# A change to a kernel

A Trainium2 kernel in raw Bass. Each change is traced through the code before it is run; then its result is given, and at the end why.

## The inputs

The reference program's inputs, by name, type and shape:

~~~text
x: float32 [1, 128, 256]
ctx_1024: float32 [1, 12544, 256]
mask_BxSxS2_bf0: bool [1, 128, 12544]
L0_xattn_Wq: float32 [256, 256]
L0_xattn_bq: float32 [256]
L0_xattn_Wk: float32 [256, 256]
L0_xattn_bk: float32 [256]
L0_xattn_Wv: float32 [256, 256]
L0_xattn_bv: float32 [256]
L0_attn_Wqvk: float32 [256, 768]
L0_attn_Wo: float32 [256, 256]
L0_ffn_w_gate: float32 [768, 256]
L0_ffn_w_up: float32 [768, 256]
L0_ffn_w_down: float32 [256, 768]
~~~

## The kernel

This version passes the check below. Parts that the changes do not touch are left out, as marked.

~~~python
import concourse.bass as bass
from concourse import mybir
from contextlib import ExitStack
H = 16
HD = 16
D = H * HD
Q = 128
SK = 12544
F = 768
P = 128
DC = D // P
KT = SK // P
T = 7
NB = KT // T
BK = T * P
HK = BK // 2
HT = H // DC
PR = H // 2
SLOTS = 3
STRIDE = SLOTS + 1
SR = 96
VW = HD + 1
TILE_ROWS = P // 4
PAIR_ROWS = P // 2
MAX_ROWS = (32, 96)
NG = H // 2
PIECES = 4
UP = (6, 8)
GROUPS = [range(g + w * UP[0], g + UP[0] + w * UP[1]) for g in range(0, T * PR, sum(UP)) for w in range(2)]
UNITS = len(GROUPS)
SLOTS_P = 4
V_TILES = [range(t, min(t + 2, T)) for t in range(0, T, 2)]
NV = len(V_TILES)
PROJECTIONS = (("k", 0, 0), None, ("v", 0), None, ("k", 0, 1), None, ("v", 1), None,
               ("k", 1, 0), None, ("v", 2), None, ("k", 1, 1), None, ("v", 3), None)
ROOT_GUESS = 1597463007.0
LEAST = -3.0e38
MAGIC = 12582912.0
EPS = 1e-5
BIG = -float(2 ** 60)
BLOCK = 32
FT = F // P
FH = F // 2
LAG = NG // 2
PREPARE_SLOT = 9
WARM_FIRST = 9
WARM_OPEN = 2
WARM_FOLD = 23
WARM_PASS = 5
WARM_SELF = (0, 0, 0, 1)
WARM = (14, 10, 8, 10, 14, 18, 6, 2)
def perceiver_layer(nc: bass.Bass, x_d, ctx_d, maskn_d, maskt_d, wqn_d, wqr_d, bqn_d, bqr_d, wk_d, bk_d, wv_d, bv_d,
                    wqvk_d, wo_d, wgate_d, wup_d, wdown_d, eye_d, headmask_d, pairmask_d, causal_d, out_d):
    f32, f32r, bf16 = mybir.dt.float32, mybir.dt.float32r, mybir.dt.bfloat16
    i32, u8 = mybir.dt.int32, mybir.dt.uint8
    ALU, ACT, AX = mybir.AluOpType, mybir.ActivationFunctionType, mybir.AxisListType
    k_hi_d = nc.dram_tensor("k_hi_scratch", [NB, DC, P, BK], f32, kind="Internal").ap()
    k_lo_d = nc.dram_tensor("k_lo_scratch", [NB, DC, P, BK], f32, kind="Internal").ap()
    v_d = nc.dram_tensor("v_scratch", [NB, P, T * H * VW], f32, kind="Internal").ap()
    with ExitStack() as stack_of_contexts:
        enter = stack_of_contexts.enter_context
        def sb(name, shape, dt=f32):
            return enter(nc.sbuf_tensor(name, shape, dt))
        def sem(name):
            return enter(nc.semaphore(name))
# ... lines 66 to 71 left out
        WN = 3 * DC * F
# ... lines 73 to 80 left out
        middle = sb("middle", [P, 4 * 8 * Q])
# ... lines 82 to 98 left out
        eye = sb("eye", [P, P])
# ... lines 100 to 111 left out
        x2 = sb("x2", [P, D])
        x3 = sb("x3", [P, D])
        xn = sb("xn", [P, D])
        xt = sb("xt", [P, DC, Q])
        block_max = sb("block_max", [P, H, 4])
        row_max, run_max = block_max[:, :, 2], block_max[:, :, 3]
        peak = sb("peak", [P, 2])
        stats = sb("stats", [P, 24])
        small = sb("small", [P, 16])
        parity_mask = sb("parity_mask", [P, 2])
        magic = sb("magic", [P, 3])
# ... lines 123 to 127 left out
        ps_a = enter(nc.psum_tensor("ps_a", [P, 7, 512], f32))
        ps_k = enter(nc.psum_tensor("ps_k", [P, 512], f32))
        ps_v = ps_a[:, 6, :]
        UNIT_BANK = (0, UP[0] // 2)
        attended = ps_k[:, :]
        ps_x = ps_a[:, 4, :]
        flipped_banks = (ps_a[:, 4, :], ps_a[:, 5, :], ps_v, ps_k[:, :])
        turn_banks = (ps_v, ps_a[:, 5, :], ps_k[:, :], ps_a[:, 0, :])
        wk_in, wv_in, w_high, eyes_set = sem("wk_in"), sem("wv_in"), sem("w_high"), sem("eyes_set")
        x_in, eye_in, wqn_in, bq_in, masks_in, rows_in = (
            sem(n) for n in ("x_in", "eye_in", "wqn_in", "bq_in", "masks_in", "rows_in"))
# ... lines 139 to 163 left out
        normed, transposed, transposed_copied = sem("normed"), sem("transposed"), sem("transposed_copied")
# ... lines 165 to 172 left out
        variance_ready, root_ready = sem("variance_ready"), sem("root_ready")
        wv_ready, wv_turned, wv_copied, wo_done = sem("wv_ready"), sem("wv_turned"), sem("wv_copied"), sem("wo_done")
        peak_ready, peak_spread = sem("peak_ready"), sem("peak_spread")
        ffn_projected, gate_ready, sig_ready = sem("ffn_projected"), sem("gate_ready"), sem("sig_ready")
        up_scale_ready, up_shifted, up_clipped, up_unshifted, both_scales_ready, up_scaled = (
            sem(n) for n in ("up_scale_ready", "up_shifted", "up_clipped", "up_unshifted", "both_scales_ready", "up_scaled"))
        o_ready, o_turned, o0_copied, o1_copied, down_done, result_ready = (
            sem(n) for n in ("o_ready", "o_turned", "o0_copied", "o1_copied", "down_done", "result_ready"))
        dve_steps = sem("dve_steps")
        s_probs_t = middle[:, H * Q:2 * H * Q].rearrange("p (j n q) -> p j n q", j=4, n=4)
        w_blocks = w_raw.rearrange("p (n b) -> p n b", b=BLOCK)
        ffn_wt = w_raw[:, DC * F:].rearrange("p (w c o) -> p w c o", w=2, c=DC)
        eye_4 = down_w[:, 0:STRIDE * P]
        down_wt = down_w[:, :].rearrange("p (t o) -> p t o", t=FT)
# ... lines 187 to 190 left out
        up_q, gate_q = late[:, 0:F], late[:, F:2 * F]
        sig = late[:, 2 * F:3 * F]
        qr = v_in[:, 0:PR * Q].rearrange("p (a q) -> p a q", a=PR)
        qh = v_in[:, PR * Q:2 * PR * Q].rearrange("p (a q) -> p a q", a=PR)
        hidden = late[:, 3 * F:4 * F]
        hidden_t = middle[:, 0:F].rearrange("p (t q) -> p t q", t=FT)
        def first_piece(tile, n):
            c, half = n % 2, slice(n // 2 * HK, (n // 2 + 1) * HK)
            return tile[:, c, half]
        def group_heads(u):
            m, e, n = u // 4, u // 2 % 2, u % 2
            rows = ((2, 3), (0, 1)) if n == 0 else ((0, 1), (2, 3))
            return [[(j, m * HT + 2 * j + e) for j in part] for part in rows]
        def copied_rows(u):
            return running[:, 2 * (u ^ 1):2 * (u ^ 1) + 2, :]
        def pair_scores(u, w):
            bank = w * (2 + 2 * (u % 2))
            return ps_a[:, bank:bank + 2, 0:HK]
        def cell(u, k, ab):
            if UP[u % 2] == 8:
                return 2 * ab + k // 4, k % 4
            if ab == 0:
                return (1, k) if k < 2 else (0, k - 2)
            return (2, k) if k < 4 else (1, k - 2)
        def max_rows(ab, part):
            row, a = MAX_ROWS[ab], part * PR // 2
            return (q_stack[row:row + 1, a:a + PR // 2, ab, :],
                    ps_a[row:row + 1, 3 + 2 * part:5 + 2 * part, :].rearrange("p n (a b q) -> p (n a) b q", a=2, b=2)[:, :, ab, :])
        def scored_in(slot):
            u = slot // 2
            return (1, u + LAG) if u < LAG else (0, u - LAG)
        block = enter(nc.Block())
        @block.sync
        def _(sp):
            sp.dma_start(x0[:], x_d).then_inc(x_in, 16)
            sp.dma_start(eye[:], eye_d).then_inc(eye_in, 16)
            sp.dma_start(w_kv[:, 0:DC * D], wk_d.rearrange("p c n -> p (c n)")).then_inc(wk_in, 16)
            for n in range(2):
                half = slice(n * HK, (n + 1) * HK)
                sp.dma_start(ctx_t.rearrange("p (c k) -> p c k", c=DC)[:, :, half], ctx_d[0][:, :, half]).then_inc(first_in[n], 16)
            sp.dma_start(w_kv[:, DC * D:], wv_d.rearrange("p c n -> p (c n)")).then_inc(wv_in, 16)
            sp.dma_start(wqn[:], wqn_d).then_inc(wqn_in, 16)
# ... lines 233 to 248 left out
            def load(s, par):
                sp.wait_ge(ctx_split, (s - 1) * PIECES)
                sp.dma_start(ctx_bufs[par], ctx_d[s]).then_inc(ctx_in[par], 16)
            def store_keys(s, par, m):
                sp.wait_ge(hi_ready, (s * DC + m + 1) * 2)
                sp.dma_start(k_hi_d[s, m], k_hi[:, par, m, :].bitcast(f32)).then_inc(hi_stored[par][m], 16)
                sp.wait_ge(lo_ready, (s * DC + m + 1) * 2)
                sp.dma_start(k_lo_d[s, m], k_lo[:, m, :].bitcast(f32)).then_inc(lo_stored[m], 16)
            def store_values(s, par):
                sp.wait_ge(v_evacuated, s * NV + NV)
                sp.dma_start(v_d[s], v_new[:, par].rearrange("p t h w -> p (t h w)")).then_inc(v_stored[par], 16)
# ... lines 260 to 266 left out
            def load_keys(b, par):
                for m in range(DC):
                    for slot in range(1, STRIDE):
                        src = (k_lo_d if slot == 2 else k_hi_d)[b, m]
                        sp.dma_start(k_stack[slot::STRIDE, par, m * PR // 2:(m + 1) * PR // 2, :].bitcast(f32),
                                     src.rearrange("(p r) k -> r p k", r=2 * HD)).then_inc(stack_in[par], 16)
            def load_values(b, par):
                sp.dma_start(v_in[:, par * T * H * VW:(par + 1) * T * H * VW], v_d[b]).then_inc(v_back[par], 16)
            def wait_keys_stored(b):
                for m in range(DC):
                    sp.wait_ge(hi_stored[b][m], 16)
                    sp.wait_ge(lo_stored[m], 16 * (b + 1))
# ... lines 279 to 322 left out
            def split_context(s, par, first):
                for n in range(PIECES):
                    pool.wait_ge(ctx_hi_ready, s * PIECES + n + 1)
                    if not first:
                        pool.wait_ge(run_taken, (s - 2) * NG + LAG + 2 * n)
                    c, half = n // 2, slice(n % 2 * HK, (n % 2 + 1) * HK)
                    nc.gpsimd.tensor_tensor(ctx_lo[:, par, c, half], ctx_bufs[par][:, c * BK:(c + 1) * BK][:, half],
                                            ctx_hi[:, par, c, half].bitcast(f32), ALU.subtract).then_inc(ctx_split, 1)
            def load_rows(s, par, first):
                if not first:
                    pool.wait_ge(mask_in[par], (s - par) * 8)
                    pool.wait_ge(max_scored, (s - 1) * NG)
                pool.dma_start(mask_b[:, par, :], maskn_d[s].bitcast(u8)).then_inc(mask_in[par], 16)
            def spread_queries(ab):
                nc.gpsimd.tensor_scalar(q_stack[:, :, ab, :], qr, row_mask[:, ab:ab + 1], 1.0, ALU.mult,
                                        ALU.mult).then_inc(q_spread, 1)
                nc.gpsimd.tensor_scalar(qh, qr, row_mask[:, 2 + ab:3 + ab], 1.0, ALU.mult, ALU.mult).then_inc(q_spread, 1)
                pool.wait_ge(q_spread, 4 * ab + 1)
                nc.gpsimd.tensor_scalar(q_stack[:, :, ab, :], q_stack[:, :, ab, :].bitcast(f32), row_mask[:, 4:5], 1.0,
                                        ALU.mult, ALU.mult).then_inc(q_spread, 1)
                pool.wait_ge(q_spread, 4 * ab + 3)
                nc.gpsimd.tensor_tensor(q_stack[:, :, ab, :], q_stack[:, :, ab, :].bitcast(f32), qh,
                                        ALU.add).then_inc(q_spread, 1)
                pool.wait_ge(q_spread, 4 * ab + 4)
# ... lines 347 to 381 left out
        def _(act):
            def high_piece(s, par, n):
                c, half = n // 2, slice(n % 2 * HK, (n % 2 + 1) * HK)
                act.wait_ge(ctx_in[par], s * 8 + par * 8)
                nc.scalar.copy(ctx_hi[:, par, c, half], ctx_bufs[par][:, c * BK:(c + 1) * BK][:, half]).then_inc(ctx_hi_ready, 1)
            def root(nth):
                act.wait_ge(variance_ready, nth)
                nc.scalar.activation(small[:, 2:3], stats[:, 9:10], ACT.Sqrt, bias=magic[:, 2:3]).then_inc(root_ready, 1)
            def high_weights(part, arrived):
                act.wait_ge(arrived, 16)
                nc.scalar.copy(w_hi[:, part].rearrange("p c n -> p (c n)"),
                               w_kv[:, part * DC * D:(part + 1) * DC * D]).then_inc(w_high, 1)
            act.wait_ge(consts_set, 6)
            nc.scalar.activation(stats[:, 20:21], magic[:, 0:1], ACT.Sqrt)
            act.wait_ge(eye_in, 16)
            nc.scalar.copy(eye_4.rearrange("p (n s) -> p n s", s=STRIDE),
                           eye[:, :].unsqueeze(2).to_broadcast([P, P, STRIDE])).then_inc(eye_spread, 1)
            root(1)
            high_weights(0, wk_in)
            for n in range(PIECES):
                act.wait_ge(first_in[n // 2], 16)
                nc.scalar.copy(first_piece(ctx_hi[:, 0], n), first_piece(ctx_bufs[0].rearrange("p (c k) -> p c k", c=DC), n)
# ... lines 404 to 406 left out
            def evacuate_keys(s, par, m, n, first):
                act.wait_ge(k_projected, (s * DC + m) * 2 + n + 1)
                if not first and n == 0:
                    act.wait_ge(hi_stored[par][m], (s - par) * 8)
                nc.scalar.activation(k_hi[:, par, m, n * HK:(n + 1) * HK], ps_k[:, 0:HK], ACT.Identity,
                                     bias=bk[:, m:m + 1]).then_inc(hi_ready, 1)
            def evacuate_values(s, par, k):
                act.wait_ge(v_projected, s * NV + k + 1)
                tiles = V_TILES[k]
                nc.scalar.copy(v_new[:, par, tiles[0]:tiles[-1] + 1, :, 0:HD],
                               ps_v[:, 0:len(tiles) * D].rearrange("p (t h d) -> p t h d", t=len(tiles), h=H)
                               ).then_inc(v_evacuated, 1)
            def copy_scores(s, u):
                act.wait_ge(max_scored, s * NG + u + 1)
                if isinstance(s, int) and s == 0:
                    nc.scalar.copy(copied_rows(u), pair_scores(u, 0)).then_inc(run_taken, 1)
                else:
                    act.wait_ge(run_taken, s * NG + u - 1)
                    nc.scalar.copy(staged[:, u % 2], pair_scores(u, 0)).then_inc(max_copied, 1)
            def evacuate(s, par, first=False, ahead=2):
                if not (isinstance(s, int) and s < 2):
                    act.wait_ge(max_scored, (s - 1) * NG)
                    act.wait_ge(v_stored[par], (s - par) * 8)
                for slot, work in enumerate(PROJECTIONS):
                    if first and slot == PREPARE_SLOT:
                        act.wait_ge(causal_in, 16)
                        nc.scalar.copy(causal_b[:], causal[:]).then_inc(eyes_set, 1)
                    if slot % 2:
                        continue
# ... lines 436 to 478 left out
            for part in range(2):
                act.wait_ge(max_rows_ready, 2 * part + 2)
                nc.scalar.mul(*max_rows(0, part), 1.0).then_inc(first_rows_set, 1)
            for par in range(2):
                act.wait_ge(v_stored[par], 16 * NB // 2)
            with act.Fori(0, NB // 2) as i:
                for u in range(2 * UNITS):
# ... lines 486 to 489 left out
                    nc.scalar.activation(probs[u % SLOTS_P][:, 0:width],
                                         ps_a[:, UNIT_BANK[u % 2]:UNIT_BANK[u % 2] + UP[u % 2] // 2, :].rearrange("p a n -> p (a n)"),
                                         ACT.Exp).then_inc(exp_done, 1)
            nc.scalar.activation(stats[:, 20:21], magic[:, 0:1], ACT.Sqrt)
            root(2)
            nc.scalar.activation(stats[:, 21:22], magic[:, 1:2], ACT.Exp)
            act.wait_ge(k2_projected, 1)
            nc.scalar.copy(k2_t.rearrange("p m k -> p (m k)"), ps_v[:, 0:D]).then_inc(k2_copied, 1)
            act.wait_ge(v2_projected, 1)
            nc.scalar.copy(v2_sb[:, :, 0:HD], ps_a[:, 5, 0:D].rearrange("p (h d) -> p h d", h=H)).then_inc(v2_copied, 1)
            for j in range(4):
                act.wait_ge(self_lowered, j + 1)
                nc.scalar.activation(s_probs_t[:, j].rearrange("p n q -> p (n q)"), flipped_banks[j], ACT.Exp,
                                     scale=1.0 / D ** 0.5).then_inc(self_exp, 1)
            nc.scalar.activation(stats[:, 22:23], magic[:, 0:1], ACT.Sqrt)
            root(3)
            nc.scalar.activation(stats[:, 23:24], magic[:, 0:1], ACT.Sigmoid)
            act.wait_ge(gate_ready, 1)
            nc.scalar.activation(sig, gate_q, ACT.Sigmoid, scale=65536.0).then_inc(sig_ready, 1)
            act.wait_ge(up_scale_ready, 1)
            nc.scalar.activation(up_q.rearrange("p (n f) -> p n f", n=2), ps_a[:, 0:2, 0:FH], ACT.Identity,
                                 bias=magic[:, 0:1], scale=small[:, 13:14]).then_inc(up_shifted, 1)
            act.wait_ge(up_clipped, 1)
            nc.scalar.activation(up_q, up_q, ACT.Identity, bias=magic[:, 1:2]).then_inc(up_unshifted, 1)
            act.wait_ge(up_unshifted, 1)
            act.wait_ge(both_scales_ready, 1)
            nc.scalar.activation(up_q, up_q, ACT.Copy, scale=small[:, 14:15]).then_inc(up_scaled, 1)
            act.wait_ge(o_turned, 1)
            nc.scalar.activation(hidden_t[:, 0:3, :].rearrange("p t q -> p (t q)"), turn_banks[0][:, 0:3 * Q],
                                 ACT.Identity, bias=magic[:, 1:2]).then_inc(o0_copied, 1)
            act.wait_ge(result_ready, 1)
            act.dma_start(out_d, x3[:]).then_inc(out_stored, 16)
        @block.vector
        def _(dve):
            steps = [0]
            def link(instruction):
                steps[0] += 1
                instruction.then_inc(dve_steps, 1)
                dve.wait_ge(dve_steps, steps[0])
            def layernorm_by_root(nth, src):
                link(nc.vector.bn_stats(stats[:, 0:6], src))
                nc.vector.bn_aggr(stats[:, 8:10], stats[:, 0:6]).then_inc(variance_ready, 1)
                dve.wait_ge(variance_ready, nth)
                nc.vector.tensor_scalar(small[:, 1:2], stats[:, 9:10], EPS, -0.5, ALU.add, ALU.mult)
                dve.wait_ge(root_ready, nth)
                link(nc.vector.reciprocal(small[:, 3:4], small[:, 2:3]))
                link(nc.vector.tensor_scalar(small[:, 6:7], small[:, 3:4], small[:, 3:4], small[:, 1:2], ALU.mult, ALU.mult))
                link(nc.vector.tensor_scalar(small[:, 5:6], small[:, 6:7], 1.5, small[:, 3:4], ALU.add, ALU.mult))
                return nc.vector.tensor_scalar(xn[:], src, stats[:, 8:9], small[:, 5:6], ALU.subtract, ALU.mult)
            def copy_turned(nth, psum):
                dve.wait_ge(transposed, nth)
                nc.vector.tensor_copy(xt[:, :, :].rearrange("p c q -> p (c q)"), psum).then_inc(transposed_copied, 1)
            nc.vector.memset(row_mask[:], 0.0).then_inc(row_mask_clear, 1)
            dve.wait_ge(x_in, 16)
            layernorm_by_root(1, x0[:]).then_inc(normed, 1)
            copy_turned(1, ps_a[:, 0, 0:D])
            def low_piece(n):
                dve.wait_ge(ctx_hi_ready, n + 1)
                nc.vector.tensor_tensor(first_piece(ctx_lo[:, 0], n), first_piece(ctx_bufs[0].rearrange("p (c k) -> p c k", c=DC), n),
                                        first_piece(ctx_hi[:, 0], n).bitcast(f32), ALU.subtract).then_inc(ctx_split, 1)
            def low_weights(part):
                dve.wait_ge(w_high, part + 1)
                nc.vector.tensor_tensor(w_lo[:, part].rearrange("p c n -> p (c n)"), w_kv[:, part * DC * D:(part + 1) * DC * D],
                                        w_hi[:, part].rearrange("p c n -> p (c n)").bitcast(f32),
                                        ALU.subtract).then_inc(w_split, 1)
            low_piece(0)
            low_piece(1)
# ... lines 557 to 559 left out
            def low_keys(s, par, m, n):
                half = slice(n * HK, (n + 1) * HK)
                dve.wait_ge(hi_ready, (s * DC + m) * 2 + n + 1)
                if n == 0 and not (isinstance(s, int) and s == 0):
                    dve.wait_ge(lo_stored[m], s * 16)
                nc.vector.scalar_tensor_tensor(k_lo[:, m, half], ps_k[:, 0:HK], bk[:, m:m + 1],
                                               k_hi[:, par, m, half].bitcast(f32), ALU.add,
                                               ALU.subtract).then_inc(lo_ready, 1)
# ... lines 568 to 577 left out
            def ask_flag(n):
                dve.wait_ge(mask_all_in[n], 16)
                nc.vector.tensor_reduce(flag_f[:, n:n + 1], mask_all[:, n * SK // 8:(n + 1) * SK // 8], AX.X,
                                        ALU.max).then_inc(flag_asked, 1)
# ... lines 582 to 590 left out
            def maximum(s, par, u):
                known = isinstance(s, int)
                dve.wait_ge(max_scored, s * NG + u + 1)
                nc.vector.tensor_reduce(block_max[:, 2 * u:2 * u + 2, par], pair_scores(u, 1), AX.X, ALU.max).then_inc(max_taken, 1)
                if not (known and s == 0):
                    if u % LAG == 0:
                        dve.wait_ge(run_taken, (s - 1) * NG + LAG + u)
                    dve.wait_ge(max_copied, (s - 1) * NG + u + 1)
                    nc.vector.tensor_tensor(copied_rows(u), copied_rows(u), staged[:, u % 2], ALU.max).then_inc(run_taken, 1)
            def fold_block_maxima(s, par):
                dve.wait_ge(max_taken, s * NG + NG)
                dve.wait_ge(row_max_ready, s + 1)
                nc.vector.tensor_tensor(row_max, row_max, block_max[:, :, par], ALU.max).then_inc(row_max_ready, 1)
            def step(s, par, slots=range(0, H, 2)):
                for slot in slots:
                    work = PROJECTIONS[slot]
                    if work[0] == "k":
                        low_keys(s, par, work[1], work[2])
                    of_last, u = scored_in(slot)
                    maximum(s - of_last, (1 - par) if of_last else par, u)
                    if u == NG - 1:
                        fold_block_maxima(s - 1, 1 - par)
# ... lines 613 to 663 left out
            nc.vector.tensor_tensor(q2_split.rearrange("p e m q -> p e (m q)"),
                                    ps_a[:, 4, 0:D].unsqueeze(1).to_broadcast([P, 2, D]),
                                    parity_mask[:, :].unsqueeze(2).to_broadcast([P, 2, D]), ALU.mult).then_inc(q2_copied, 1)
            for j in range(4):
                dve.wait_ge(self_scored, 1)
                nc.vector.tensor_reduce(self_max[:, 4 * j:4 * j + 4], ps_a[:, j, :].rearrange("p (n k) -> p n k", n=4),
                                        AX.X, ALU.max, negate=True).then_inc(self_max_ready, 1)
            for half in range(2):
                dve.wait_ge(self_attended, half + 1)
                nc.vector.tensor_copy(sums_sb[:, half * D:(half + 1) * D], ps_a[:, half, half * D:(half + 1) * D]
                                      ).then_inc(self_copied, 1)
# ... lines 675 to 683 left out
            dve.wait_ge(wv_turned, 1)
            nc.vector.tensor_copy(xt[:, :, :].rearrange("p c q -> p (c q)"), ps_k[:, 0:D]).then_inc(wv_copied, 1)
            dve.wait_ge(wo_done, 1)
            link(nc.vector.tensor_tensor(x2[:], ps_x[:, 0:D], x1[:], ALU.add))
            def ask_peak(views):
                for n, view in enumerate(views):
                    last = nc.vector.tensor_reduce(peak[:, n:n + 1], view, AX.X, ALU.max, apply_absolute_value=True)
                last.then_inc(peak_ready, 1)
            def scales(nth, count, at):
                dve.wait_ge(peak_spread, nth)
                link(nc.vector.tensor_reduce(small[:, at:at + 1], ps_x[:, 0:count * P], AX.X, ALU.max))
                link(nc.vector.tensor_scalar(small[:, at:at + 1], small[:, at:at + 1], 1.0 / 32767.0, 1e-12,
                                             ALU.mult, ALU.max))
                return nc.vector.reciprocal(small[:, at + 1:at + 2], small[:, at:at + 1])
            def round_up_to_magic(dst, src, at):
                link(nc.vector.tensor_scalar(dst, src, small[:, at + 1:at + 2], MAGIC, ALU.mult, ALU.add))
                return nc.vector.tensor_scalar(dst, dst, MAGIC + 32767.0, MAGIC - 32768.0, ALU.min, ALU.max)
            link(layernorm_by_root(3, x2[:]))
            ask_peak([xn[:]])
            link(scales(1, 1, 8))
            round_up_to_magic(xn[:], xn[:], 8).then_inc(normed, 1)
            dve.wait_ge(transposed, 3)
            nc.vector.tensor_scalar(xt[:, :, :].rearrange("p c q -> p (c q)"), ps_k[:, 0:D], MAGIC, small[:, 8:9],
                                    ALU.subtract, ALU.mult).then_inc(transposed_copied, 1)
            up_ps, gate_ps = ps_a[:, 0:2, 0:FH], ps_a[:, 2:4, 0:FH]
            for n in range(2):
                dve.wait_ge(ffn_projected, n + 1)
                last = nc.vector.tensor_reduce(peak[:, n:n + 1], gate_ps[:, n, :], AX.X, ALU.max, apply_absolute_value=True)
            last.then_inc(peak_ready, 1)
            link(scales(2, 2, 8))
            link(nc.vector.tensor_scalar(small[:, 10:11], small[:, 8:9], 1.0 / 65536.0, None, ALU.mult))
            link(round_up_to_magic(gate_q.rearrange("p (n f) -> p n f", n=2), gate_ps, 8))
            nc.vector.tensor_scalar(gate_q, gate_q, MAGIC, small[:, 10:11], ALU.subtract, ALU.mult).then_inc(gate_ready, 1)
            dve.wait_ge(ffn_projected, 4)
            ask_peak([up_ps[:, n, :] for n in range(2)])
            dve.wait_ge(sig_ready, 1)
            link(nc.vector.tensor_scalar(sig, sig, 65536.0, MAGIC, ALU.mult, ALU.add))
            scales(3, 2, 12).then_inc(up_scale_ready, 1)
            link(nc.vector.tensor_scalar(sig, sig, MAGIC + 65535.0, MAGIC, ALU.min, ALU.subtract))
            link(nc.vector.scalar_tensor_tensor(hidden, sig, 0.0, gate_q, ALU.max, ALU.mult))
            ask_peak([hidden])
            dve.wait_ge(up_shifted, 1)
            nc.vector.tensor_scalar(up_q, up_q, MAGIC + 32767.0, MAGIC - 32768.0, ALU.min, ALU.max).then_inc(up_clipped, 1)
            link(scales(4, 1, 8))
            nc.vector.tensor_scalar(small[:, 14:15], small[:, 8:9], small[:, 12:13], None, ALU.mult).then_inc(both_scales_ready, 1)
            link(round_up_to_magic(hidden, hidden, 8))
            dve.wait_ge(up_scaled, 1)
            link(nc.vector.scalar_tensor_tensor(hidden, hidden, MAGIC, up_q, ALU.subtract, ALU.mult))
            ask_peak([hidden])
            link(scales(5, 1, 8))
            for n in range(2):
                half = hidden[:, n * FH:(n + 1) * FH]
                round_up_to_magic(half, half, 8).then_inc(o_ready, 1)
            dve.wait_ge(o_turned, 2)
            nc.vector.tensor_scalar(hidden_t[:, 3:6, :].rearrange("p t q -> p (t q)"), turn_banks[1][:, 0:3 * Q],
                                    MAGIC, None, ALU.subtract).then_inc(o1_copied, 1)
            dve.wait_ge(down_done, 1)
            nc.vector.scalar_tensor_tensor(x3[:], ps_k[:, 0:D], small[:, 8:9], x2[:], ALU.mult, ALU.add).then_inc(result_ready, 1)
        @block.tensor
        def _(pe):
            part_pairs = ((w_hi, ctx_hi), (w_hi, ctx_lo), (w_lo, ctx_hi))
            terms = [(w, part, c) for w, part in part_pairs for c in range(DC)]
            def project_keys(s, par, m, n):
                very_first = isinstance(s, int) and s == 0 and m == 0 and n == 0
                if not very_first:
                    pe.wait_ge(lo_ready, (s * DC + m) * 2 + n)
                for k, (w, part, c) in enumerate(terms):
                    if very_first:
                        pe.wait_ge((ctx_hi_ready, ctx_split, w_split)[k // DC], c + 1 if k < 2 * DC else 1)
                    last = nc.tensor.matmul(ps_k[:, 0:HK], w[:, 0, c, m * P:(m + 1) * P],
                                            part[:, par, c, n * HK:(n + 1) * HK], start=(k == 0), stop=(k == len(terms) - 1))
                last.then_inc(k_projected, 1)
            def project_values(s, par, k):
                if not (isinstance(s, int) and s == 0 and k == 0):
                    pe.wait_ge(v_evacuated, s * NV + k)
                for n, t in enumerate(V_TILES[k]):
                    for j, (w, part, c) in enumerate(terms):
                        last = nc.tensor.matmul(ps_v[:, n * D:(n + 1) * D], part[:, par, c, t * P:(t + 1) * P],
                                                w[:, 1, c, :], start=(j == 0), stop=(j == len(terms) - 1))
                last.then_inc(v_projected, 1)
            def project(s, par, slot):
                work = PROJECTIONS[slot]
                if work is None:
                    return
                if work[0] == "k":
                    project_keys(s, par, *work[1:])
                else:
                    project_values(s, par, work[1])
# ... lines 772 to 799 left out
            def keep_clock(bank, count):
                for _ in range(count):
                    nc.tensor.matmul(bank, zeros_b[:, 0:P], zeros_b[:], start=True, stop=True)
# ... lines 803 to 841 left out
                def slots(s, par, which):
                    for slot in which:
                        project(s, par, slot)
                        of_last, u = scored_in(slot)
                        score_for_max(s - of_last, (1 - par) if of_last else par, u, masked)
                def step(s, par):
                    pe.wait_ge(ctx_split, (s + 1) * PIECES)
                    slots(s, par, range(0, H, 2))
# ... lines 850 to 895 left out
                def add_up(b_par, u, slot):
                    for k in range(2 * len(GROUPS[u])):
                        t, h = divmod(2 * GROUPS[u][0] + k, H)
                        j, c = h % 4, h // 4
                        bank, at = cell(u, k // 2, k % 2)
                        col = bank * 4 + at
                        last = nc.tensor.matmul(attended[32 * j:32 * j + VW, c * Q:(c + 1) * Q], v_ring[:, b_par, t, h, :],
                                                probs[slot][:, col * Q:(col + 1) * Q], start=False, stop=False,
                                                skip_group_check=True)
                    last.then_inc(prob_slots_free, 1)
                def arrive(b, par):
                    pe.wait_ge(stack_in[par], (b - par) * 48 + 96)
                    if masked:
                        pe.wait_ge(mask_t_in[par], (b - par) * 8 + 16)
# ... lines 910 to 936 left out
            def finish():
# ... lines 938 to 941 left out
                def turn_rows(nth):
                    pe.wait_ge(normed, nth)
                    for c in range(DC):
                        last = nc.tensor.transpose(ps_k[:, c * Q:(c + 1) * Q], xn[:, c * P:(c + 1) * P], eye[:])
                    last.then_inc(transposed, 1)
                    pe.wait_ge(transposed_copied, nth)
                for j in range(4):
                    nc.tensor.matmul(ps_a[:, j, :], big_eye[:], causal_b[:, :].unsqueeze(1).to_broadcast([P, 4, Q]),
                                     start=True, stop=False, skip_group_check=True)
                keep_clock(ps_v, WARM[0])
                turn_rows(2)
                pe.wait_ge(attn_w_in, 32)
                def project_rows(out, at):
                    for c in range(DC):
                        last = nc.tensor.matmul(out, wqvk[:, c, at:at + P], xt[:, c, :], start=(c == 0), stop=(c == DC - 1))
                    return last
# ... lines 958 to 966 left out
                def self_scores(banks, flipped):
                    for m in range(DC):
                        for e in range(2):
                            for j in range(4):
                                rows = slice(j * TILE_ROWS, (j + 1) * TILE_ROWS)
                                q, keys = q2_split[rows, e, m, :], k2_t[rows, m, :]
                                n = 2 * m + e
                                last = nc.tensor.matmul(banks[j][:, n * Q:(n + 1) * Q], keys if flipped else q, q if flipped else keys,
                                                        start=False, stop=not flipped, skip_group_check=True)
                    return last
                def causal_terms(js):
                    for j in js:
                        nc.tensor.matmul(flipped_banks[j], causal_b[:], big_eye[:].unsqueeze(1).to_broadcast([P, 4, Q]),
                                         start=True, stop=False, skip_group_check=True)
# ... lines 981 to 987 left out
                def lower(j):
                    pe.wait_ge(self_max_ready, j + 1)
                    for n in range(4):
                        at = 4 * j + n
                        last = nc.tensor.matmul(flipped_banks[j][:, n * Q:(n + 1) * Q], self_max[:, at:at + 1].to_broadcast([P, P]),
                                                eye_b[:], start=False, stop=True, skip_group_check=True)
                    last.then_inc(self_lowered, 1)
                def attend_self(j):
                    pe.wait_ge(self_exp, j + 1)
                    for n in range(4):
                        h = n // 2 * HT + 2 * j + n % 2
                        last = nc.tensor.matmul(ps_a[32 * n:32 * n + VW, j // 2, j * Q:(j + 1) * Q], v2_sb[:, h, :], s_probs_t[:, j, n, :],
                                                start=True, stop=True, skip_group_check=True)
                    return last
# ... lines 1002 to 1021 left out
                last.then_inc(wo_done, 1)
                def spread_peaks(nth, count):
                    pe.wait_ge(peak_ready, nth)
                    for n in range(count):
                        last = nc.tensor.matmul(ps_x[:, n * P:(n + 1) * P], peak[:, n:n + 1].to_broadcast([P, P]), eye[:],
                                                start=True, stop=True)
                    last.then_inc(peak_spread, 1)
                keep_clock(ps_v, WARM[1])
                spread_peaks(1, 1)
                keep_clock(ps_v, WARM[2])
                turn_rows(3)
                pe.wait_ge(weights_ready, 1)
                for w in (1, 0):
                    for n in range(2):
                        for c in range(DC):
                            last = nc.tensor.matmul(ps_a[:, 2 * w + n, 0:FH], xt[:, c, :], ffn_wt[:, w, c, n * FH:(n + 1) * FH],
                                                    start=(c == 0), stop=(c == DC - 1))
                            if (w, n, c) == (0, 0, 0):
                                spread_peaks(2, 2)
                        last.then_inc(ffn_projected, 1)
                keep_clock(ps_v, WARM[3])
                spread_peaks(3, 2)
                keep_clock(ps_v, WARM[4])
                spread_peaks(4, 1)
                keep_clock(ps_v, WARM[5])
                spread_peaks(5, 1)
                keep_clock(ps_v, WARM[6])
                for t in range(FT):
                    if t % 3 == 0:
                        pe.wait_ge(o_ready, t // 3 + 1)
                    last = nc.tensor.transpose(turn_banks[t // 3][:, (t % 3) * Q:(t % 3 + 1) * Q], hidden[:, t * P:(t + 1) * P], eye[:])
                    if t % 3 == 2:
                        last.then_inc(o_turned, 1)
                for t in range(FT):
                    if t % 3 == 0:
                        pe.wait_ge(o1_copied if t else o0_copied, 1)
                    last = nc.tensor.matmul(ps_k[:, 0:D], hidden_t[:, t, :], down_wt[:, t, :], start=(t == 0), stop=(t == FT - 1))
                last.then_inc(down_done, 1)
            for masked in (False, True):
                with pe.If(masked_flag == int(masked)):
                    attend(masked)
                    finish()
def kernel(x, ctx_1024, mask_BxSxS2_bf0, L0_xattn_Wq, L0_xattn_bq, L0_xattn_Wk, L0_xattn_bk, L0_xattn_Wv, L0_xattn_bv,
# ... lines 1065 to 1068 left out
    def chunks(w):
        return np.ascontiguousarray(np.asarray(w).reshape(-1, P, np.asarray(w).shape[1]).transpose(1, 0, 2))
    def squares(w):
        n_out, n_in = np.asarray(w).shape
        w = np.asarray(w).reshape(n_out // 32, 32, n_in // P, P // 32, 32)
        return w.transpose(3, 1, 2, 0, 4).reshape(P, n_in // P * n_out)
    def words(a):
        return np.ascontiguousarray(a).view(np.int32)
# ... lines 1077 to 1104 left out
    for name, a in arrays.items():
        a = np.ascontiguousarray(a)
        inputs[f"in_{name}"] = a
        args.append(nc.dram_tensor(f"in_{name}", a.shape, mybir.dt.from_np(a.dtype), kind="ExternalInput").ap())
    out = nc.dram_tensor("out", (Q, D), mybir.dt.float32, kind="ExternalOutput").ap()
# ... lines 1110 to 1113 left out
~~~

## The check

Each version is built for the chip and then run in the instruction-level simulator with its race detector on. The run must end, and the outputs must be finite and agree with the reference within bounds. A version can fail by a data race, a semaphore race, a deadlock, NaN or inf, wrong values, a read of memory that it has not written, or a refusal by the build. The simulator fills memory that was never written with NaN and refuses most reads of bytes that still belong to an earlier tile.

## Change 1, to the kernel above

~~~diff
--- before.py
+++ after.py
@@ -36,6 +36,7 @@
 ROOT_GUESS = 1597463007.0
 LEAST = -3.0e38
 MAGIC = 12582912.0
+TILE_PARTS = (slice(0, 1), slice(1, 3), slice(3, 6))
 EPS = 1e-5
 BIG = -float(2 ** 60)
 BLOCK = 32
@@ -48,7 +49,7 @@
 WARM_FOLD = 23
 WARM_PASS = 5
 WARM_SELF = (0, 0, 0, 1)
-WARM = (14, 10, 8, 10, 14, 18, 6, 2)
+WARM = (14, 10, 7, 8, 9, 13, 6, 2)
 def perceiver_layer(nc: bass.Bass, x_d, ctx_d, maskn_d, maskt_d, wqn_d, wqr_d, bqn_d, bqr_d, wk_d, bk_d, wv_d, bv_d,
                     wqvk_d, wo_d, wgate_d, wup_d, wdown_d, eye_d, headmask_d, pairmask_d, causal_d, out_d):
     f32, f32r, bf16 = mybir.dt.float32, mybir.dt.float32r, mybir.dt.bfloat16
@@ -132,7 +133,6 @@
         attended = ps_k[:, :]
         ps_x = ps_a[:, 4, :]
         flipped_banks = (ps_a[:, 4, :], ps_a[:, 5, :], ps_v, ps_k[:, :])
-        turn_banks = (ps_v, ps_a[:, 5, :], ps_k[:, :], ps_a[:, 0, :])
         wk_in, wv_in, w_high, eyes_set = sem("wk_in"), sem("wv_in"), sem("w_high"), sem("eyes_set")
         x_in, eye_in, wqn_in, bq_in, masks_in, rows_in = (
             sem(n) for n in ("x_in", "eye_in", "wqn_in", "bq_in", "masks_in", "rows_in"))
@@ -176,8 +176,10 @@
         ffn_projected, gate_ready, sig_ready = sem("ffn_projected"), sem("gate_ready"), sem("sig_ready")
         up_scale_ready, up_shifted, up_clipped, up_unshifted, both_scales_ready, up_scaled = (
             sem(n) for n in ("up_scale_ready", "up_shifted", "up_clipped", "up_unshifted", "both_scales_ready", "up_scaled"))
-        o_ready, o_turned, o0_copied, o1_copied, down_done, result_ready = (
-            sem(n) for n in ("o_ready", "o_turned", "o0_copied", "o1_copied", "down_done", "result_ready"))
+        rows_rounded, gate_scale_ready, gate_shifted = sem("rows_rounded"), sem("gate_scale_ready"), sem("gate_shifted")
+        last_scale_ready, part_shifted, part_ready, down_done, result_ready = (
+            sem(n) for n in ("last_scale_ready", "part_shifted", "part_ready", "down_done", "result_ready"))
+        gate_size_ready, signs_taken, signs_ready = sem("gate_size_ready"), sem("signs_taken"), sem("signs_ready")
         dve_steps = sem("dve_steps")
         s_probs_t = middle[:, H * Q:2 * H * Q].rearrange("p (j n q) -> p j n q", j=4, n=4)
         w_blocks = w_raw.rearrange("p (n b) -> p n b", b=BLOCK)
@@ -193,7 +195,8 @@
         qr = v_in[:, 0:PR * Q].rearrange("p (a q) -> p a q", a=PR)
         qh = v_in[:, PR * Q:2 * PR * Q].rearrange("p (a q) -> p a q", a=PR)
         hidden = late[:, 3 * F:4 * F]
-        hidden_t = middle[:, 0:F].rearrange("p (t q) -> p t q", t=FT)
+        gate_size = middle[:, 0:F]
+        gate_sign, up_sign = (middle[:, F + n * FH:F + (n + 1) * FH].bitcast(bf16) for n in range(2))
         def first_piece(tile, n):
             c, half = n % 2, slice(n // 2 * HK, (n // 2 + 1) * HK)
             return tile[:, c, half]
@@ -397,6 +400,7 @@
             nc.scalar.copy(eye_4.rearrange("p (n s) -> p n s", s=STRIDE),
                            eye[:, :].unsqueeze(2).to_broadcast([P, P, STRIDE])).then_inc(eye_spread, 1)
             root(1)
+            nc.scalar.activation(stats[:, 21:22], magic[:, 1:2], ACT.Exp)
             high_weights(0, wk_in)
             for n in range(PIECES):
                 act.wait_ge(first_in[n // 2], 16)
@@ -504,8 +508,15 @@
             nc.scalar.activation(stats[:, 22:23], magic[:, 0:1], ACT.Sqrt)
             root(3)
             nc.scalar.activation(stats[:, 23:24], magic[:, 0:1], ACT.Sigmoid)
+            act.wait_ge(transposed, 3)
+            nc.scalar.copy(xt[:, :, :].rearrange("p c q -> p (c q)"), ps_k[:, 0:D]).then_inc(transposed_copied, 1)
+            act.wait_ge(gate_scale_ready, 1)
+            nc.scalar.activation(gate_q[:, FH:F], ps_a[:, 3, 0:FH], ACT.Identity, bias=magic[:, 0:1],
+                                 scale=small[:, 9:10]).then_inc(gate_shifted, 1)
             act.wait_ge(gate_ready, 1)
-            nc.scalar.activation(sig, gate_q, ACT.Sigmoid, scale=65536.0).then_inc(sig_ready, 1)
+            nc.scalar.activation(sig, gate_q, ACT.Sigmoid).then_inc(sig_ready, 1)
+            nc.scalar.activation(gate_size, gate_q, ACT.Abs).then_inc(gate_size_ready, 1)
+            nc.scalar.activation(gate_sign, gate_q, ACT.Sign).then_inc(signs_taken, 1)
             act.wait_ge(up_scale_ready, 1)
             nc.scalar.activation(up_q.rearrange("p (n f) -> p n f", n=2), ps_a[:, 0:2, 0:FH], ACT.Identity,
                                  bias=magic[:, 0:1], scale=small[:, 13:14]).then_inc(up_shifted, 1)
@@ -513,10 +524,13 @@
             nc.scalar.activation(up_q, up_q, ACT.Identity, bias=magic[:, 1:2]).then_inc(up_unshifted, 1)
             act.wait_ge(up_unshifted, 1)
             act.wait_ge(both_scales_ready, 1)
-            nc.scalar.activation(up_q, up_q, ACT.Copy, scale=small[:, 14:15]).then_inc(up_scaled, 1)
-            act.wait_ge(o_turned, 1)
-            nc.scalar.activation(hidden_t[:, 0:3, :].rearrange("p t q -> p (t q)"), turn_banks[0][:, 0:3 * Q],
-                                 ACT.Identity, bias=magic[:, 1:2]).then_inc(o0_copied, 1)
+            nc.scalar.activation(up_q, up_q, ACT.Abs, scale=small[:, 14:15]).then_inc(up_scaled, 1)
+            nc.scalar.activation(up_sign.rearrange("p (n f) -> p n f", n=2), ps_a[:, 0:2, 0:FH], ACT.Sign).then_inc(signs_taken, 1)
+            act.wait_ge(last_scale_ready, 1)
+            for part in TILE_PARTS[1:]:
+                columns = hidden[:, part.start * Q:part.stop * Q]
+                nc.scalar.activation(columns, columns, ACT.Identity, bias=magic[:, 0:1],
+                                     scale=small[:, 9:10]).then_inc(part_shifted, 1)
             act.wait_ge(result_ready, 1)
             act.dma_start(out_d, x3[:]).then_inc(out_stored, 16)
         @block.vector
@@ -695,48 +709,61 @@
                 link(nc.vector.tensor_scalar(small[:, at:at + 1], small[:, at:at + 1], 1.0 / 32767.0, 1e-12,
                                              ALU.mult, ALU.max))
                 return nc.vector.reciprocal(small[:, at + 1:at + 2], small[:, at:at + 1])
-            def round_up_to_magic(dst, src, at):
-                link(nc.vector.tensor_scalar(dst, src, small[:, at + 1:at + 2], MAGIC, ALU.mult, ALU.add))
+            def shift_up(dst, src, at):
+                return nc.vector.tensor_scalar(dst, src, small[:, at + 1:at + 2], MAGIC, ALU.mult, ALU.add)
+            def limit(dst):
                 return nc.vector.tensor_scalar(dst, dst, MAGIC + 32767.0, MAGIC - 32768.0, ALU.min, ALU.max)
-            link(layernorm_by_root(3, x2[:]))
+            layernorm_by_root(2, x2[:]).then_inc(normed, 1)
+            dve.wait_ge(normed, 3)
             ask_peak([xn[:]])
             link(scales(1, 1, 8))
-            round_up_to_magic(xn[:], xn[:], 8).then_inc(normed, 1)
-            dve.wait_ge(transposed, 3)
-            nc.vector.tensor_scalar(xt[:, :, :].rearrange("p c q -> p (c q)"), ps_k[:, 0:D], MAGIC, small[:, 8:9],
-                                    ALU.subtract, ALU.mult).then_inc(transposed_copied, 1)
+            dve.wait_ge(transposed_copied, 3)
+            turned_rows = xt[:, :, :].rearrange("p c q -> p (c q)")
+            link(shift_up(turned_rows, turned_rows, 8))
+            link(limit(turned_rows))
+            nc.vector.tensor_scalar(turned_rows, turned_rows, MAGIC, small[:, 8:9], ALU.subtract, ALU.mult).then_inc(rows_rounded, 1)
             up_ps, gate_ps = ps_a[:, 0:2, 0:FH], ps_a[:, 2:4, 0:FH]
             for n in range(2):
                 dve.wait_ge(ffn_projected, n + 1)
                 last = nc.vector.tensor_reduce(peak[:, n:n + 1], gate_ps[:, n, :], AX.X, ALU.max, apply_absolute_value=True)
             last.then_inc(peak_ready, 1)
-            link(scales(2, 2, 8))
-            link(nc.vector.tensor_scalar(small[:, 10:11], small[:, 8:9], 1.0 / 65536.0, None, ALU.mult))
-            link(round_up_to_magic(gate_q.rearrange("p (n f) -> p n f", n=2), gate_ps, 8))
-            nc.vector.tensor_scalar(gate_q, gate_q, MAGIC, small[:, 10:11], ALU.subtract, ALU.mult).then_inc(gate_ready, 1)
+            scales(2, 2, 8).then_inc(gate_scale_ready, 1)
+            dve.wait_ge(gate_scale_ready, 1)
+            link(shift_up(gate_q[:, 0:FH], gate_ps[:, 0, :], 8))
+            dve.wait_ge(gate_shifted, 1)
+            link(limit(gate_q))
+            nc.vector.tensor_scalar(gate_q, gate_q, MAGIC, small[:, 8:9], ALU.subtract, ALU.mult).then_inc(gate_ready, 1)
             dve.wait_ge(ffn_projected, 4)
             ask_peak([up_ps[:, n, :] for n in range(2)])
             dve.wait_ge(sig_ready, 1)
-            link(nc.vector.tensor_scalar(sig, sig, 65536.0, MAGIC, ALU.mult, ALU.add))
+            link(nc.vector.tensor_scalar(sig, sig, 65535.0 / 65536.0, MAGIC / 65536.0, ALU.min, ALU.add))
+            link(nc.vector.tensor_scalar(sig, sig, MAGIC / 65536.0, None, ALU.subtract))
             scales(3, 2, 12).then_inc(up_scale_ready, 1)
-            link(nc.vector.tensor_scalar(sig, sig, MAGIC + 65535.0, MAGIC, ALU.min, ALU.subtract))
-            link(nc.vector.scalar_tensor_tensor(hidden, sig, 0.0, gate_q, ALU.max, ALU.mult))
-            ask_peak([hidden])
+            dve.wait_ge(gate_size_ready, 1)
+            nc.vector.tensor_tensor_reduce(hidden, sig, gate_size, 1.0, 0.0, ALU.mult, ALU.max, peak[:, 0:1]).then_inc(peak_ready, 1)
             dve.wait_ge(up_shifted, 1)
-            nc.vector.tensor_scalar(up_q, up_q, MAGIC + 32767.0, MAGIC - 32768.0, ALU.min, ALU.max).then_inc(up_clipped, 1)
+            limit(up_q).then_inc(up_clipped, 1)
             link(scales(4, 1, 8))
             nc.vector.tensor_scalar(small[:, 14:15], small[:, 8:9], small[:, 12:13], None, ALU.mult).then_inc(both_scales_ready, 1)
-            link(round_up_to_magic(hidden, hidden, 8))
+            link(shift_up(hidden, hidden, 8))
+            link(nc.vector.tensor_scalar(hidden, hidden, MAGIC + 32767.0, MAGIC, ALU.min, ALU.subtract))
             dve.wait_ge(up_scaled, 1)
-            link(nc.vector.scalar_tensor_tensor(hidden, hidden, MAGIC, up_q, ALU.subtract, ALU.mult))
-            ask_peak([hidden])
-            link(scales(5, 1, 8))
-            for n in range(2):
-                half = hidden[:, n * FH:(n + 1) * FH]
-                round_up_to_magic(half, half, 8).then_inc(o_ready, 1)
-            dve.wait_ge(o_turned, 2)
-            nc.vector.tensor_scalar(hidden_t[:, 3:6, :].rearrange("p t q -> p (t q)"), turn_banks[1][:, 0:3 * Q],
-                                    MAGIC, None, ALU.subtract).then_inc(o1_copied, 1)
+            nc.vector.tensor_tensor_reduce(hidden, hidden, up_q, 1.0, 0.0, ALU.mult, ALU.max, peak[:, 0:1]).then_inc(peak_ready, 1)
+            dve.wait_ge(signs_taken, 2)
+            nc.vector.tensor_tensor(gate_sign, gate_sign, up_sign, ALU.mult).then_inc(signs_ready, 1)
+            scales(5, 1, 8).then_inc(last_scale_ready, 1)
+            dve.wait_ge(last_scale_ready, 1)
+            for n, part in enumerate(TILE_PARTS):
+                at = slice(part.start * Q, part.stop * Q)
+                columns = hidden[:, at]
+                if n == 0:
+                    link(shift_up(columns, columns, 8))
+                else:
+                    dve.wait_ge(part_shifted, n)
+                if n == 0:
+                    dve.wait_ge(signs_ready, 1)
+                link(nc.vector.tensor_scalar(columns, columns, MAGIC + 32767.0, MAGIC, ALU.min, ALU.subtract))
+                nc.vector.tensor_tensor(columns, columns, gate_sign[:, at], ALU.mult).then_inc(part_ready, 1)
             dve.wait_ge(down_done, 1)
             nc.vector.scalar_tensor_tensor(x3[:], ps_k[:, 0:D], small[:, 8:9], x2[:], ALU.mult, ALU.add).then_inc(result_ready, 1)
         @block.tensor
@@ -944,12 +971,12 @@
                     for c in range(DC):
                         last = nc.tensor.transpose(ps_k[:, c * Q:(c + 1) * Q], xn[:, c * P:(c + 1) * P], eye[:])
                     last.then_inc(transposed, 1)
-                    pe.wait_ge(transposed_copied, nth)
                 for j in range(4):
                     nc.tensor.matmul(ps_a[:, j, :], big_eye[:], causal_b[:, :].unsqueeze(1).to_broadcast([P, 4, Q]),
                                      start=True, stop=False, skip_group_check=True)
                 keep_clock(ps_v, WARM[0])
                 turn_rows(2)
+                pe.wait_ge(transposed_copied, 2)
                 pe.wait_ge(attn_w_in, 32)
                 def project_rows(out, at):
                     for c in range(DC):
@@ -1027,18 +1054,21 @@
                                                 start=True, stop=True)
                     last.then_inc(peak_spread, 1)
                 keep_clock(ps_v, WARM[1])
+                turn_rows(3)
                 spread_peaks(1, 1)
                 keep_clock(ps_v, WARM[2])
-                turn_rows(3)
                 pe.wait_ge(weights_ready, 1)
+                pe.wait_ge(rows_rounded, 1)
                 for w in (1, 0):
-                    for n in range(2):
+                    for t in range(FT):
                         for c in range(DC):
-                            last = nc.tensor.matmul(ps_a[:, 2 * w + n, 0:FH], xt[:, c, :], ffn_wt[:, w, c, n * FH:(n + 1) * FH],
+                            last = nc.tensor.matmul(ps_a[:, 2 * w + t // 3, (t % 3) * Q:(t % 3 + 1) * Q],
+                                                    ffn_wt[:, w, c, t * P:(t + 1) * P], xt[:, c, :],
                                                     start=(c == 0), stop=(c == DC - 1))
-                            if (w, n, c) == (0, 0, 0):
+                            if (w, t, c) == (0, 1, 0):
                                 spread_peaks(2, 2)
-                        last.then_inc(ffn_projected, 1)
+                        if t % 3 == 2:
+                            last.then_inc(ffn_projected, 1)
                 keep_clock(ps_v, WARM[3])
                 spread_peaks(3, 2)
                 keep_clock(ps_v, WARM[4])
@@ -1046,16 +1076,10 @@
                 keep_clock(ps_v, WARM[5])
                 spread_peaks(5, 1)
                 keep_clock(ps_v, WARM[6])
-                for t in range(FT):
-                    if t % 3 == 0:
-                        pe.wait_ge(o_ready, t // 3 + 1)
-                    last = nc.tensor.transpose(turn_banks[t // 3][:, (t % 3) * Q:(t % 3 + 1) * Q], hidden[:, t * P:(t + 1) * P], eye[:])
-                    if t % 3 == 2:
-                        last.then_inc(o_turned, 1)
-                for t in range(FT):
-                    if t % 3 == 0:
-                        pe.wait_ge(o1_copied if t else o0_copied, 1)
-                    last = nc.tensor.matmul(ps_k[:, 0:D], hidden_t[:, t, :], down_wt[:, t, :], start=(t == 0), stop=(t == FT - 1))
+                for n, part in enumerate(TILE_PARTS):
+                    pe.wait_ge(part_ready, n + 1)
+                    for t in range(part.start, part.stop):
+                        last = nc.tensor.matmul(ps_k[:, 0:D], hidden[:, t * Q:(t + 1) * Q], down_wt[:, t, :], start=(t == 0), stop=(t == FT - 1))
                 last.then_inc(down_done, 1)
             for masked in (False, True):
                 with pe.If(masked_flag == int(masked)):
~~~

### Trace

1. Hunks, in order.
- Constants: `TILE_PARTS` added; `WARM[2]` to `WARM[5]` are smaller.
- `turn_banks` is removed; `o_ready`, `o_turned`, `o0_copied` and `o1_copied` give way to `rows_rounded`, `gate_scale_ready`, `gate_shifted`, `last_scale_ready`, `part_shifted`, `part_ready`, `gate_size_ready`, `signs_taken`, `signs_ready`.
- `hidden_t` is replaced by `gate_size` and the bf16 `gate_sign` and `up_sign` in `middle`.
- ScalarE: an early Exp into `stats[:, 21:22]`; a copy of `ps_k` to `xt`; half of the gate shift; Abs and Sign; two part shifts.
- VectorE: helpers split; third layernorm now `layernorm_by_root(2, x2[:])`; quantization moves after the turn; new reduces; sign product; parts loop.
- TensorE: the wait leaves `turn_rows`; FFN products are built transposed in `ps_a` banks 0 to 3; the down product reads `hidden` directly.

2. New views in `middle`. Its row is 4*8*128 = 4096 fp32. `gate_size` is columns 0 to 767. `gate_sign` is 768 to 1151 and `up_sign` 1152 to 1535, each 384 fp32, which is 768 bf16. `s_probs_t` starts at 2048. The three views are disjoint and in bounds. Other users of the low columns are left out. Within the new tail, ScalarE writes `gate_size` and `gate_sign` before `gate_size_ready` and the first `signs_taken`, and VectorE waits for each.

3. Early Exp: it reads `magic[:, 1:2]` after `consts_set >= 6` and writes a scratch cell in `stats`. The cell 21 is outside cells 0 to 9 used by the layernorm. Nothing printed reads it.

4. Turning rows. ScalarE waits `transposed >= 3` and then copies `ps_k` to `xt`. Do three increments exist? `turn_rows(2)` and `turn_rows(3)` are printed, and the first turn is matched by `copy_turned(1, ...)`. VectorE waits `transposed_copied >= 3` before it rewrites `xt`. TensorE waits `rows_rounded >= 1` before the FFN. `turn_rows(3)` waits `normed >= 3`. The order is closed by `pe.wait_ge(rows_rounded, 1)`, which also covers the read of `ps_k` before the down product overwrites it.

5. FFN layout. For w=1, t=0, 1, 2 writes bank 2 at columns 0:128, 128:256, 256:384; t=3 to 5 does bank 3. For w=0 the banks are 0 and 1. `ffn_projected` rises at t=2 and t=5 of each w, to 4. A start in a bank clears its written-bits, yet each 128-column group is complete before the next starts, so no partial sum is lost. `spread_peaks(2, 2)` falls between c=0 and c=1 of t=1, w=0, but it writes bank 4. The open group in bank 0 keeps its bits. VectorE and ScalarE read banks 2 and 3 during writes to banks 0 and 1, so no bank is shared.

6. Gate split. VectorE shifts columns 0:FH from bank 2, ScalarE shifts FH:F from bank 3 after `gate_scale_ready`. `limit(gate_q)` follows both `link` and `dve.wait_ge(gate_shifted, 1)`. The halves are disjoint and joined correctly.

7. The third layernorm. `layernorm_by_root(2, x2[:])` replaces `layernorm_by_root(3, x2[:])`. What do its waits mean with nth=2? Inside are:
`nc.vector.bn_aggr(...).then_inc(variance_ready, 1)`, `dve.wait_ge(variance_ready, nth)`, a `tensor_scalar` reading `stats[:, 9:10]`, `dve.wait_ge(root_ready, nth)`, and `reciprocal(small[:, 3:4], small[:, 2:3])`.
How high are the counts before this call? ScalarE runs `root(1)`, `root(2)` and `root(3)`; each waits for that many `variance_ready` and increments `root_ready` once. The first VectorE call is printed with nth 1; the second is in left-out lines that the diff does not alter. The baseline passed with nth 3 here, so two aggregates and two roots came before. `k2` and the self-attention between depend on the second layernorm through `turn_rows(2)`, so both counts are already 2 well before `x2` exists.

8. Consequence on the first semaphore. The third `bn_aggr` will raise `variance_ready` from 2 to 3, but the wait for 2 passes at once. The next `tensor_scalar` reads `stats[:, 9:10]` with nothing waiting on the `bn_aggr` that writes it. The Trainium skill ("VectorE: DVE Perf Modes") states that the drain after every DVE op does not make a same-engine read-after-write safe, and that a semaphore or one intervening op removes the stale read it measured. The final subtract reads `stats[:, 8:9]` only after later links, so that read is not the same problem.

9. Consequence on the second semaphore. `root_ready` is 2, so `dve.wait_ge(root_ready, 2)` passes before `root(3)` has run. `root(3)` itself waits `variance_ready >= 3`, so it starts only after the aggregate, on ScalarE, and writes `small[:, 2:3]`. VectorE's `reciprocal` reads that cell. Is there another order? Between the wait and the reciprocal there is no other wait, and `link` waits only on `dve_steps`. Nothing orders the ScalarE write against the VectorE read. The read can take the root of layernorm 2, which would also give a wrong scale for `xn`.

10. `normed`. The new line increments it once and then waits for 3; the earlier count is 2. This is right, and it orders `ask_peak([xn[:]])` but not `small`.

11. Remaining tail. `signs_taken` reaches 2 after the `up_sign` write; VectorE waits for 2 before the product. `up_sign` reads banks 0 and 1, which hold the up product until the end; the third peak read of those banks precedes `up_scale_ready`, which ScalarE waited for. `last_scale_ready` lets ScalarE shift columns 128:384 and 384:768 of `hidden` while VectorE handles 0:128; each later part waits `part_shifted >= 1`, then 2. The `hidden` written by the second reduce is complete, since `peak_spread >= 5` follows its `peak_ready`.

12. Down product. `part_ready` rises to 3; TensorE waits 1, 2, 3 for tiles 0, 1 to 2, 3 to 5. `hidden[:, t*Q:(t+1)*Q]` holds feature rows by query columns, the form the stationary operand needs. The last `tensor_tensor` of each part follows a `link`. No cycle shows: every new wait is for an earlier producer.

13. Weighing. The third layernorm's stale thresholds leave the `root(3)` write of `small[:, 2:3]` and the reciprocal's read unordered on every schedule, with the unordered read of `stats[:, 9:10]` just before it. Wrong values could follow, but the race detector should object first. The forecast is a data race.

Verdict before the run: it fails with a data race (chance of passing: 3 in 100).

### Result

The version failed with a data race.

~~~text
RaceCondition: Single-core race (core 0)
READ(stats) without proper synchronization with prior op WRITE(stats) which is DVE instruction #356, but this READ is only synchronized with DVE instructions through #355.
Prior Instruction I-1519 : DVE BNStatsAggregate wait:S[dve_steps]>=32 out=[dt.float32@stats_set+8:[[24, 128], [1, 2]]] in=[dt.float32@stats_set:[[24, 128], [1, 6]]]  update:S[variance_ready]++1
Current Instruction I-1521 : DVE TensorScalarPtr wait:S[variance_ready]>=2 out=[dt.float32@small_set+1:[[16, 128], [1, 1]]] in=[dt.float32@stats_set+9:[[24, 128], [1, 1]], 0.00001, -0.5] op0=AluOpType.add reverse0=False op1=AluOpType.mult reverse1=False apply_transpose=False is_tensor_scalar_addr=False is_scalar_tensor_tensor=False is_tensor_tensor_scan=False negate_second_output=False 
~~~

## Trying a fix

Steps 7 and 8 found this fault. I-1519, DVE instruction #356, is the third `bn_aggr`; I-1521 is the `tensor_scalar` reading `stats[:, 9:10]` behind `variance_ready>=2`. Its write must be awaited at 3. Passing `nth` 3 also closes step 9's `root_ready` race.

~~~diff
--- before.py
+++ after.py
@@ -714,5 +714,5 @@
             def limit(dst):
                 return nc.vector.tensor_scalar(dst, dst, MAGIC + 32767.0, MAGIC - 32768.0, ALU.min, ALU.max)
-            layernorm_by_root(2, x2[:]).then_inc(normed, 1)
+            layernorm_by_root(3, x2[:]).then_inc(normed, 1)
             dve.wait_ge(normed, 3)
             ask_peak([xn[:]])
~~~

With 3, the `tensor_scalar` waits for the third aggregate and the `reciprocal` for the `small[:, 2:3]` that `root(3)` writes. Both counts reach 3, so no wait is left unmet. The race stopped the run before the rewritten tail, so a second fault could hide there: an earlier user of the low columns of `middle` in left-out lines, or values outside the bounds. The printed waits of the tail look complete, so a pass is likely. Chance of passing: 88 in 100.

The patched version passed the check.

The pass confirms that asking for the third count cures the reported race. It also shows that the rewritten tail, which the first failure had kept from a full run, holds in the simulator; the patched version was not run on a chip. The `root_ready` handoff is mended by the same argument but had no message of its own. No overlap that a correct program could use is given up, and the rest of the change stays. That both counts stand at 2 before the call rests partly on left-out lines.

## Why change 1 failed

The deciding rule is that, where a read rests on a wait on a cumulative semaphore alone, the wait must name a count that cannot be reached before the producer of the bytes read has completed. The code shows it: the helper raises `variance_ready` and then waits for `nth`, and `root(3)` raises `root_ready` for the third time. Before the change the same helper lines were protected by the argument 3. A chip would be exposed to harm through both handoffs; not run.

The trace in hindsight. Steps 7 and 8 decided it, and step 8 names exactly the reported `stats` pair. The prior count of 2 in step 7, and of `normed` in step 10, rested on left-out lines; the message supports it for `variance_ready`. Step 13 put the root handoff first, but the checker stopped earlier, at the `stats` read. The second fault, in step 9, appears in no message; the patched version does not have it. Its pass also bears out what steps 2, 5, 6, 11 and 12 found sound in the new views and the tail, for the simulator only.

To carry over. When a call that passes an ordinal to waits on cumulative semaphores is rewritten, count the increments made before it and check that each threshold includes the increment of this call's own producer, on its own engine and across engines, unless another wait already orders the read.
